# A change to a kernel

A Trainium2 kernel in Tile for eight cores. Each change is traced through the code before it is run; then its result is given, and at the end why.

## The inputs

From the reference program:

~~~python
kernel_name = 'mk_adaln_d1_jaxref_r8_442876'
~~~

The reference program's inputs, by name, type and shape, before any split over the cores:

~~~text
L0_attn_X: bfloat16 [4, 1024, 128]
L0_attn_Wq: bfloat16 [128, 128]
L0_attn_bq: bfloat16 [128]
L0_attn_Wk: bfloat16 [128, 128]
L0_attn_bk: bfloat16 [128]
L0_attn_Wv: bfloat16 [128, 128]
L0_attn_bv: bfloat16 [128]
L0_attn_Wo: bfloat16 [128, 128]
L0_attn_bo: bfloat16 [128]
L0_ffn_Wqkv: bfloat16 [6, 128, 3072]
L0_ffn_q_scale: bfloat16 [6, 64]
L0_ffn_k_scale: bfloat16 [6, 64]
L0_ffn_Wo: bfloat16 [6, 1024, 128]
L0_ffn_ln_g: bfloat16 [6, 128]
L0_ffn_ln_b: bfloat16 [6, 128]
L0_ffn_W1: bfloat16 [6, 128, 682]
L0_ffn_b1: bfloat16 [6, 682]
L0_ffn_W2: bfloat16 [6, 341, 128]
L0_ffn_b2: bfloat16 [6, 128]
L0_c: bfloat16 [4, 128]
L0_wmod: bfloat16 [128, 768]
~~~

## The kernel

This version passes the check below. Parts that the changes do not touch are left out, as marked.

~~~python
import numpy as np
import ml_dtypes
import concourse.bass as bass
from concourse import mybir
AF = mybir.ActivationFunctionType
ALU = mybir.AluOpType
bf = mybir.dt.bfloat16
f32 = mybir.dt.float32
T = 512
H = 34
W = H + T
NEG = -1e30
# ... lines 13 to 16 left out
def _tables():
    half = np.arange(0, 64, 2, dtype=np.float64)
    inv = 1.0 / 10000.0 ** (half / 64)
    base = (half + 0.4 * 64) / (1.4 * 64)
    t = np.arange(-H, T, dtype=np.float64)
    ang = inv[:, None] * t[None, :]
    sc = base[:, None] ** ((t[None, :] - 239.0) / 16.0)
    tabs = np.stack([np.cos(ang) * sc, np.sin(ang) * sc, np.cos(ang) / sc, np.sin(ang) / sc])
    tabs = np.tile(tabs, (1, 4, 1)).transpose(1, 0, 2)
    kk = (np.arange(128) % 64)[:, None]
    a = np.arange(96)[None, :]
    m = np.where((kk <= a) & (a <= kk + 32), 0.0, NEG)
    mask = m
    a = np.arange(33)[None, :]
# ... lines 31 to 49 stand in the diff
    b = ml_dtypes.bfloat16
# ... lines 51 to 57 stand in the diff
    nc = tc.nc
# ... lines 59 to 68 stand in the diff
    flag_d = nc.inline_tensor(flag_np, name="k_flag")
    X = ins["L0_attn_X"].rearrange("b s d -> (b s) d")
    with (
        tc.sbuf_pool(name="wts", bufs=1) as wp,
        tc.sbuf_pool(name="keep", bufs=1) as kp,
        tc.psum_pool(name="big", bufs=3) as big,
        tc.psum_pool(name="small", bufs=2) as small,
    ):
        def bigt(name):
            return big.tile([128, 2, 512], f32, name=name, tag="big")
        def smallt(name, shape=(128, 512), dt=f32):
            return small.tile(list(shape), dt, name=name, tag="small")
        A.preload_act_table_set(LN_SET)
        sp, gq = nc.sync, nc.gpsimd
        stream = tc.sbuf_pool(name="st2", bufs=2)
        s2 = stream.__enter__()
# ... lines 85 to 91 stand in the diff
        R = prep.tile([128, 128], bf, name="R")
        R2 = prep.tile([128, 128], bf, name="R2")
        c_b = prep.tile([128, 1], bf, name="c_b")
        ones32 = prep.tile([128, 32], bf, name="ones32")
        wpad = prep.tile([128, 2, 4, 4, 32], bf, name="wpad")
# ... lines 97 to 101 left out
        sp.dma_start(out=Xt[:, 0:4, :], in_=X[bass.ds(pid * 512, 512), :].rearrange("(p t) d -> p t d", t=4))
        nc.scalar.dma_start(out=cst[:, 0:128], in_=cst_d[:, 0:128])
        sp.dma_start(out=wmod[:], in_=ins["L0_wmod"][:, :])
        nc.scalar.dma_start(
            out=Xt[:, 4:8, :],
            in_=X[bass.ds((pid // 2) * 1024 + (1 - odd) * 512, 512), :].rearrange("(p t) d -> p t d", t=4),
        )
        for i, nm in ((1, "Wk"), (0, "Wq"), (2, "Wv"), (3, "Wo")):
            sp.dma_start(out=wat[:, i, :], in_=ins["L0_attn_" + nm][:, :])
        nc.scalar.dma_start(out=cst[:, 128:], in_=cst_d[:, 128:])
# ... lines 112 to 121 stand in the diff
            rows[name] = o
            o += n
            if n0 is None:
                return R[o - n : o, :]
            return R2[o - n - n0 : o - n0, :]
        b1 = ins["L0_ffn_b1"]
        for nm in ("bq", "bk"):
            src = ins["L0_attn_" + nm].rearrange("(u g e) -> u g e", u=4, g=4)
            gq.dma_start(out=put(nm, 4).rearrange("u (g e) -> u g e", g=4)[:, :, 0:8], in_=src)
        gq.dma_start(out=put("bo", 1), in_=ins["L0_attn_bo"].rearrange("(o d) -> o d", o=1))
        gq.dma_start(out=bv_row[:], in_=ins["L0_attn_bv"].rearrange("(o d) -> o d", o=1))
# ... lines 133 to 140 stand in the diff
        wo_all = wp.tile([128, 6, 8, 128], bf, name="wo_all")
        w1_all = wp.tile([128, 6, 682], bf, name="w1_all")
        w2_all = wp.tile([128, 6, 3, 128], bf, name="w2_all")
        wqk = []
        def load_wqk(l):
            t_ = wp.tile([128, 2048], bf, name="wstage", bufs=1)
            sp.dma_start(out=t_[:], in_=ins["L0_ffn_Wqkv"][l, :, 0:2048])
            t2_ = wp.tile([128, 2, 4, 2, 4, 32], bf, name="wqk", bufs=3)
# ... lines 149 to 154 left out
        sp.dma_start(out=w1_all[:], in_=ins["L0_ffn_W1"].rearrange("l d f -> d l f"))
        load_wqk(0)
        sp.dma_start(out=wv_all[:], in_=ins["L0_ffn_Wqkv"][:, :, 2048:3072].rearrange("l d f -> d l f"))
        sp.dma_start(out=wo_all[:], in_=ins["L0_ffn_Wo"].rearrange("l (c p) d -> p l c d", p=128))
        for l in range(6):
            sp.dma_start(out=w2_all[:, l, 0:2, :], in_=ins["L0_ffn_W2"][l, 0:256, :].rearrange("(c p) d -> p c d", p=128))
        sp.dma_start(out=w2_all[0:85, :, 2, :], in_=ins["L0_ffn_W2"][:, 256:341, :].rearrange("l p d -> p l d"))
        sp.dma_start(out=put("lng", 6), in_=ins["L0_ffn_ln_g"][:, :])
        sp.dma_start(out=put("lnb", 6), in_=ins["L0_ffn_ln_b"][:, :])
        sp.dma_start(out=put("b2", 6), in_=ins["L0_ffn_b2"][:, :])
        for nm, src in (("qs", "L0_ffn_q_scale"), ("ks", "L0_ffn_k_scale")):
            for ab in range(2):
                dst = put(f"{nm}{ab}", 6)
                for g in range(4):
                    sp.dma_start(out=dst[:, 32 * g : 32 * g + 32], in_=ins[src][:, 32 * ab : 32 * ab + 32])
        for c in range(3):
            for nm, off in (("b1a", 0), ("b1g", 341)):
                n = min(128, 341 - c * 128)
                sp.dma_start(out=put(f"{nm}{c}", 6)[:, 0:n], in_=b1[:, off + c * 128 : off + c * 128 + n])
# ... lines 174 to 176 left out
        eps = kp.tile([128, 1], f32, name="eps")
# ... lines 178 to 182 left out
        def token_norm(m):
            ks = slice(4 * m, 4 * m + 4)
# ... lines 185 to 188 left out
            A.activation(rs[:, ks], mv[:, ks, 1], AF.Ln, bias=eps[:])
            A.activation(rs[:, ks], rs[:, ks], AF.Exp, scale=-0.5)
            for k in range(4 * m, 4 * m + 4):
                V.tensor_scalar(xn[:, k, :], Xt[:, k, :], mv[:, k, 0:1], rs[:, k : k + 1], op0=ALU.subtract, op1=ALU.mult)
        vec = kp.tile([128, nrows], f32, name="vec")
# ... lines 194 to 199 left out
        ones1 = kp.tile([1, 128], bf, name="ones1")
        V.memset(ones1[:], 1.0)
        nqs = kp.tile([128, 12], f32, name="nqs")
        def modulation(mp, c_col, wmod_, mod_):
            e_ = mp.tile([128, 1], f32, name="e_")
            A.activation(e_[:], c_col, AF.Exp, scale=-1.0)
# ... lines 206 to 217 left out
            V.tensor_reduce(mod_[:], ps[:], op=ALU.add, axis=mybir.AxisListType.X)
# ... lines 219 to 221 left out
            ab_ = mp.tile([128, 2], f32, name="ab")
# ... lines 223 to 228 left out
        mod = kp.tile([128, 6], f32, name="mod")
        gabo = kp.tile([128, 1], f32, name="gabo")
        modulation(prep, c_b[:], wmod, mod)
        token_norm(0)
        ps = smallt("ps_vec0", (128, 128), bf)
# ... lines 234 to 237 left out
        X1 = kp.tile([128, T], f32, name="X1res")
        rall = kp.tile([128, 6 * 64], f32, name="rall")
        rng_a = kp.tile([128, 2, 3, 2], f32, name="rng_a")
        with tc.sbuf_pool(name="att", bufs=1) as ap, tc.sbuf_pool(name="attp", bufs=4) as app:
# ... lines 242 to 270 left out
            def proj_k(u, m):
                ps = smallt("ps_k")
                PE.matmul(ps[:], wpad[:, 1, u].rearrange("d g e -> d (g e)"), hT[:, 512 * m : 512 * m + 512], start=True, stop=True)
                if u == m == 0:
                    A.activation(KT[:, u, 512 * m : 512 * m + 512], ps[:], AF.Identity, bias=vcol("bk", u))
# ... lines 276 to 288 left out
            def busy(ps, n, cols=512):
                for _ in range(n):
                    PE.matmul(ps, ident, cst[:, 0:cols], start=True, stop=True, skip_group_check=True)
            def scores(h, u, kp_):
                sc = [bigt("sca"), bigt("scb")]
                for kk in range(2):
                    kb = 2 * kp_ + kk
                    for g in range(4):
                        r0 = slice(32 * g, 32 * g + 8)
                        PE.matmul(
                            sc[g // 2][:, g % 2, 256 * kk : 256 * kk + 256],
                            KT[r0, u, 128 * kb : 128 * kb + 128], QT[r0, u, 256 * h : 256 * h + 256],
                            start=True, stop=True, tile_position=(32 * g, 0), skip_group_check=True,
                        )
                for i in range(2):
                    p_ = app.tile([128, 2, 512], bf, name="pm", bufs=6)
                    A.activation(p_[:], sc[i][:], AF.Exp, scale=1.0 / float(np.sqrt(8.0)))
                    pm[h, u, kp_, i] = p_
            def values(h, u, kp_):
                if kp_ == 0:
                    acc[h, u] = smallt("acc", (128, 2, 256))
                for kk in range(2):
                    kb = 2 * kp_ + kk
                    for what in range(2):
                        for g in range(4):
                            PE.matmul(
                                acc[h, u][32 * g : 32 * g + 32, what, :], ones32[:] if what else VA[:, kb, 4 * u + g, :],
                                pm[h, u, kp_, g // 2][:, g % 2, 256 * kk : 256 * kk + 256],
                                start=(kb == 0 and what == 0), stop=(kb == 7), tile_position=(0, 32 * g), skip_group_check=True,
                            )
# ... lines 319 to 341 left out
            def out_b(h):
# ... lines 343 to 348 left out
                else:
                    A.activation(sq0[:, hs], xc[:, hs], AF.Square)
            def out_c(h):
                hs = slice(256 * h, 256 * h + 256)
                ps = smallt("ps_var0", (128, 256))
                PE.matmul(ps[:], mean_w, sq0[:, hs], start=True, stop=True)
                A.activation(lv[:, hs], ps[:], AF.Ln, bias=eps[:])
                A.activation(lv[:, hs], lv[:, hs], AF.Exp, scale=-0.5)
# ... lines 357 to 365 left out
                else:
                    A.copy(xs[64:128, H + 257 : H + T], x[64:128, 256 : T - 1])
            def tables(l):
                TC = TCs[l] = s2.tile([128, 2, 2, W], bf, name="TC")
                TS = TSs[l] = s2.tile([128, 2, 2, W], bf, name="TS")
# ... lines 371 to 376 left out
            every = [kp.tile([128, 8, H], bf, name=f"every{i}") for i in range(2)]
# ... lines 378 to 383 left out
            vt = kp.tile([128, 8, 8, 66], bf, name="V0")
            vh = kp.tile([128, 8, 66], bf, name="VH0")
            flag64 = kp.tile([128, 64], bf, name="flag64")
            with tc.manual_schedule(engines={mybir.EngineType.PE, mybir.EngineType.Activation}):
# ... lines 388 to 392 left out
                scores(*steps[0])
                recs = {}
                for k, (h, u, k_) in enumerate(steps):
                    if k + 1 < 32:
                        scores(*steps[k + 1])
# ... lines 398 to 400 left out
                    values(h, u, k_)
# ... lines 402 to 416 left out
                    if k == 11:
# ... lines 418 to 420 left out
                        lnb_b = kp.tile([128, 6], bf, name="lnb_b")
# ... lines 422 to 457 left out
        with (
            tc.sbuf_pool(name="wk", bufs=3) as wk,
            tc.sbuf_pool(name="wk1", bufs=1) as w1p,
        ):
# ... lines 462 to 470 left out
            def layer(l, x, xs, ev):
# ... lines 472 to 478 left out
                sqs = {}
# ... lines 480 to 482 left out
                def unit(u, w):
                    ps = bigt("ps_qk")
                    busy(ps[:, 0, :], 1)
                    for ab in range(2):
                        PE.matmul(ps[:, ab, :], wview(w, u, ab), xm, start=True, stop=True)
                    e = Es[u, w] = wk.tile([128, 2, 512], bf, name="E", bufs=6)
                    A.copy(e[:], ps[:])
                def square(u, w):
                    e = Es[u, w]
                    sq = sqs[u, w] = wk.tile([128, 2, 512], bf, name="sq", bufs=4)
                    if u in (1, 3):
                        A.activation(sq[:], e[:], AF.Square)
                    else:
                        (V if u == 0 else G).tensor_tensor(sq[:], e[:], e[:], op=ALU.mult)
                t2p = {}
                def rope_pool(w):
                    t2 = t2p[w] = wk.tile([128, 2, 512], bf, name="t2p", bufs=2)
                    for ab in range(2):
                        G.tensor_tensor(t2[:, ab, :], Es[3, w][:, 1 - ab, :], TS[:, w, ab, H:W], op=ALU.mult)
                def rope(u, w):
                    e = Es.pop((u, w))
                    t1 = wk.tile([128, 2, 512], bf, name="t1", tag="t1", bufs=2)
# ... lines 505 to 507 left out
                    else:
                        t2 = wk.tile([128, 2, 512], bf, name="t2", bufs=2)
# ... lines 510 to 512 left out
                def vproj(j):
                    ps = smallt("ps_vj")
                    c0 = 1 if j < 0 else H + 64 * j
                    wv = wv_all[:, l].rearrange("d (a s f) -> d a s f", a=2, s=2)
                    for s in range(2):
                        PE.matmul(ps[64 * s : 64 * s + 64, :], xs[:, c0 : c0 + 64], wv[:, :, s, :], start=True, stop=True, tile_position=(0, 64 * s))
                    pv3 = ps[:].rearrange("p (h d) -> p h d", h=8)
                    if j < 0:
                        A.mul(vh[:, :, 0:64], pv3, flag[:])
# ... lines 522 to 552 stand in the diff
                        nbs = nbss.pop((pp, s))
                        for w in range(2):
                            d_ = dest(u, w)
                            V.tensor_tensor(d_, d_, nbs[:, w : w + 1, :].to_broadcast([128, 2, 512]), op=ALU.mult)
                EH = wk.tile([128, 2, 4, 2, 33], bf, name="EH", bufs=1)
                def halo_unit():
                    psh = bigt("psh")
                    for w in range(2):
                        for u in range(4):
                            for ab in range(2):
                                PE.matmul(psh[:, w, 33 * (2 * u + ab) : 33 * (2 * u + ab) + 33], wview(w, u, ab), xs[:, 1:H], start=True, stop=True)
                    A.copy(EH[:].rearrange("p w u a f -> p w (u a f)"), psh[:, :, 0:264])
                    sqh = wk.tile([128, 2, 4, 2, 33], bf, name="sqh", bufs=1)
# ... lines 566 to 593 stand in the diff
                    t2h = wk.tile([128, 2, 4, 2, 33], bf, name="t2h", bufs=1)
                    for w in range(2):
                        f = slice(32, 33) if w == 0 else slice(0, 33)
                        n = 1 if w == 0 else 33
                        tf = slice(1 + f.start, 1 + f.stop)
                        for ab in range(2):
                            G.tensor_tensor(
                                t1h[:, w, :, ab, f], EH[:, w, :, ab, f], TC[:, w, ab : ab + 1, tf].to_broadcast([128, 4, n]), op=ALU.mult
                            )
                            G.tensor_tensor(
                                t2h[:, w, :, ab, f], EH[:, w, :, 1 - ab, f], TS[:, w, ab : ab + 1, tf].to_broadcast([128, 4, n]), op=ALU.mult
                            )
                        dst = Q[:, :, :, 31:32] if w == 0 else KH[:, :, :, 0:33]
                        G.tensor_tensor(dst, t1h[:, w, :, :, f], t2h[:, w, :, :, f], op=ALU.add)
                def scores(pp, i, nbusy):
                    sc = [bigt("sc0"), bigt("sc1")]
                    busy(sc[0][:, 0, :], nbusy)
                    for c in range(4):
                        for g in range(4):
                            r0 = slice(32 * g, 32 * g + 32)
                            PE.matmul(
                                sc[g // 2][32 * c : 32 * c + 32, g % 2, 0:384].rearrange("p (j q) -> p j q", j=4), ident[r0, r0],
                                (mask if c % 2 == g % 2 else mask_r)[r0, :].unsqueeze(1).to_broadcast([32, 4, 96]),
                                start=True, stop=False, tile_position=(32 * g, 32 * c), skip_group_check=True,
                            )
                    for jj in range(4):
                        j = 4 * i + jj
                        n = 96 if j < 7 else 64
                        for ab in range(2):
                            for s in range(2):
                                for g in range(4):
                                    r0 = slice(32 * g, 32 * g + 32)
                                    PE.matmul(
                                        sc[g // 2][64 * s : 64 * s + 64, g % 2, 96 * jj : 96 * jj + n],
                                        K[r0, 2 * pp + s, ab, 64 * j : 64 * j + 64],
                                        Q[r0, 2 * pp + s, ab, 32 + 64 * j : 32 + 64 * j + n],
                                        start=False, stop=True, tile_position=(32 * g, 64 * s), skip_group_check=True,
                                    )
                    for gp in range(2):
                        p = wk.tile([128, 2, 4, 96], bf, name="P", bufs=8)
                        A.activation(p[:].rearrange("p i j q -> p i (j q)"), sc[gp][:, :, 0:384], AF.Exp, scale=8.0)
                        P[pp, i, gp] = p
                def pblk(pp, g, j):
                    return P[pp, j // 4, g // 2][:, g % 2, j % 4, :]
                PH = wk.tile([128, 4, 2, 33], bf, name="PH", bufs=2)
                def halo_scores(pp):
                    sc = [bigt("sch0"), bigt("sch1")]
                    for g in range(4):
                        PE.matmul(sc[g // 2][:, g % 2, 0:33], ident, mask_h[:, 0:33], start=True, stop=False, skip_group_check=True)
                    for ab in range(2):
                        for s in range(2):
                            for g in range(4):
                                r0 = slice(32 * g, 32 * g + 32)
                                PE.matmul(
                                    sc[g // 2][64 * s : 64 * s + 33, g % 2, 0:33],
                                    KH[r0, 2 * pp + s, ab, 0:33], Q[r0, 2 * pp + s, ab, 31:64],
                                    start=False, stop=True, tile_position=(32 * g, 64 * s), skip_group_check=True,
                                )
                    for gp in range(2):
                        A.activation(PH[:, 2 * gp : 2 * gp + 2, pp, :], sc[gp][:, :, 0:33], AF.Exp, scale=8.0)
                attns = {}
                def values(t, pp):
                    if pp == 0:
                        attns[t] = wk.tile([128, 16, 64], bf, name="attn", tag="attn", bufs=4)
                    pv = bigt("pv")
                    def mm(s, out, lt, rh, pos, start=False):
                        PE.matmul(out, lt, rh, start=start, stop=True, tile_position=pos, skip_group_check=True)
                    for s in range(2):
                        hs = slice(64 * s, 64 * s + 64)
                        mm(s, pv[:, s, 260:261], ident[hs, :], cst[hs, 0:1], (64 * s, 0), True)
                    for j, dq, q0, q1 in ((2 * t, 0, 0, 96), (2 * t + 1, 64, 0, 64), (2 * t - 1, 0, 64, 96)):
                        for g in range(4):
                            hh = 4 * pp + g
                            for s in range(2):
                                hs = slice(64 * s, 64 * s + 64)
                                out = pv[dq : dq + q1 - q0, s, 65 * g : 65 * g + 65]
                                if j < 0:
                                    hs = slice(64 * s, 64 * s + 33)
                                    mm(s, out, PH[hs, g, pp, 1:33], vh[hs, hh, 0:65], (64 * s, 0))
                                else:
                                    mm(s, out, pblk(pp, g, j)[hs, q0:q1], vt[hs, j, hh, 0:65], (64 * s, dq))
                    pv4 = pv[:, :, 0:260].rearrange("p s (g d) -> p s g d", g=4)
                    b0 = 64 * l + 16 * t + 8 * pp
                    rec = rall[:, b0 : b0 + 8].rearrange("p (s g) -> p s g", s=2)
                    V.reciprocal(rec, pv4[:, :, :, 64])
                    V.tensor_tensor(
                        attns[t][:, 8 * pp : 8 * pp + 8, :].rearrange("p (s g) d -> p s g d", s=2),
                        pv4[:, :, :, 0:64], rec.unsqueeze(3).to_broadcast([128, 2, 4, 64]), op=ALU.mult,
                    )
                def flip(t, pp):
                    ps = smallt("ps_at", (128, 4, 128), bf)
                    at = attns[t][:].rearrange("p h d -> p (h d)")
                    for c in range(4):
                        PE.transpose(ps[:, c, :], at[:, 512 * pp + 128 * c : 512 * pp + 128 * c + 128], ident)
                    A.copy(attnT[:, 4 * pp : 4 * pp + 4, 128 * t : 128 * t + 128], ps[:])
                x1 = s2.tile([128, T], f32, name="x1", bufs=1)
                xs2 = s2.tile([128, T], bf, name="xs2", bufs=1)
                def query_m1():
                    nh = bigt("nh")
                    for k2 in (0, 4):
                        for pp in range(2):
                            for g in range(4):
                                for s in range(2):
                                    h0 = 64 * s
                                    col = 2 * pp + g // 2
                                    q0 = 64 * (g % 2)
                                    p1 = PH[h0 : h0 + 33, g, pp, 0:1]
                                    lt = vh[h0 : h0 + 33, 4 * pp + g, 0:64] if k2 == 0 else flag64[h0 : h0 + 33, :]
                                    PE.matmul(nh[q0 : q0 + 64, s, k2 + col : k2 + col + 1], lt, p1, start=True, stop=True, tile_position=(h0, q0), skip_group_check=True)
                    rh = wk.tile([128, 2, 4], f32, name="rh", bufs=1)
                    V.tensor_scalar(rh[:], nh[:, :, 4:8], 1e-30, None, op0=ALU.max)
                    V.reciprocal(rh[:], rh[:])
                    aTh = wk.tile([128, 4, 2], bf, name="aTh", bufs=1)
                    V.tensor_tensor(aTh[:].rearrange("p c s -> p s c"), nh[:, :, 0:4], rh[:], op=ALU.mult)
                    return aTh
                def wo_m1(aTh):
                    ps = smallt("ps_wh", (128, 1))
                    for c in range(8):
                        pp, s, gg = c // 4, (c // 2) % 2, c % 2
                        PE.matmul(ps[:], wo_all[:, l, c, :], aTh[:, 2 * pp + gg, s : s + 1], start=(c == 0), stop=(c == 7))
# ... lines 714 to 719 left out
                def wo_half(hf):
                    c0, c1 = 256 * hf, 256 * hf + 256
                    ps = smallt("ps_wo", (128, 256))
                    for c in range(4, 8):
                        PE.matmul(ps[:], wo_all[:, l, c, :], attnT[:, c, c0:c1], start=(c == 4), stop=(c == 7))
                    V.tensor_tensor(x1[:, c0:c1], ps[:], x1[:, c0:c1], op=ALU.add)
                    d1 = min(c1, T - 1)
                    A.copy(xs2[64:128, c0 + 1 : d1 + 1], x1[64:128, c0:d1])
                    V.tensor_copy(xs2[0:64, c0:c1], x1[0:64, c0:c1])
                xnew = s2.tile([128, T], f32, name="x")
                xsn = s2.tile([128, W], bf, name="xs") if l < 5 else None
                hn = wk.tile([128, T], bf, name="hn", tag="hn", bufs=1)
                lnsq = wk.tile([128, T], bf, name="lnsq", tag="lnsq", bufs=1)
                lnv = wk.tile([128, T], f32, name="lnv", tag="lnv", bufs=1)
                def ln(hf):
                    hs = slice(256 * hf, 256 * hf + 256)
                    ps = smallt("ps_xc", (128, 256))
                    PE.matmul(ps[:], center, xs2[:, hs], start=True, stop=True)
                    A.activation(lnsq[:, hs], ps[:], AF.Square)
                    pv_ = bigt("ps_var")
                    busy(pv_[:, 0, :], 2)
                    PE.matmul(pv_[:, 0, 0:256], mean_w, lnsq[:, hs], start=True, stop=True)
                    A.activation(lnv[:, hs], pv_[:, 0, 0:256], AF.Ln, bias=eps[:])
                    A.activation(lnv[:, hs], lnv[:, hs], AF.Exp, scale=-0.5)
                    V.tensor_tensor(hn[:, hs], ps[:], lnv[:, hs], op=ALU.mult)
                def ff_up(hn):
                    us, pss = [], []
                    for c in range(3):
                        n = min(128, 341 - 128 * c)
                        ps = bigt("ps_f")
                        busy(ps[:, 0, :], 4 if c == 0 else 0)
# ... lines 751 to 753 left out
                        gl = wk.tile([128, T], bf, name="gl", bufs=3)
                        A.activation(gl[0:n, :], ps[0:n, 1, :], AF.Gelu, bias=vcol(f"b1g{c}", l)[0:n])
                        uu = wk.tile([128, T], bf, name="uu", bufs=3)
# ... lines 757 to 759 left out
                def ff_down(us):
                    ps = smallt("ps_w2")
                    busy(ps[:], 2)
# ... lines 763 to 773 left out
                    if l < 5:
                        A.copy(xsn[64:128, H + 1 : H + T], xnew[64:128, 0 : T - 1])
# ... lines 776 to 778 left out
                with tc.manual_schedule(engines={E_.PE, E_.Activation, E_.DVE}):
                    unit(0, 0)
                    square(0, 0)
                    unit(0, 1)
                    square(0, 1)
                    unit(1, 0)
                    unit(1, 1)
# ... lines 786 to 797 stand in the diff
                    unit(3, 0)
                    rope_pool(0)
                    vproj(1)
                    spread(0, nn0, 2)
                    rope(1, 1)
                    unit(3, 1)
                    rope_pool(1)
                    square(3, 0)
                    square(3, 1)
                    scale(0)
                    vproj(2)
                    vproj(3)
                    scores(0, 0, 0)
# ... lines 811 to 845 stand in the diff
                    aTh = query_m1()
                    flip(0, 1)
                    values(3, 1)
                    wo_m1(aTh)
                    wo_half(0)
                    flip(3, 1)
# ... lines 852 to 856 left out
                    A.preload_act_table_set("gelu_and_others")
                    us = ff_up(hn)
                    if l < 5:
                        A.preload_act_table_set(LN_SET)
# ... lines 861 to 866 left out
            fin = wk.tile([128, 514], bf, name="fin", tag="attn", bufs=4)
            lo_, hi_ = float(2.0**-96), float(2.0**96)
            nr = 6 * 64
            ok = wk.tile([128, nr], f32, name="ok", tag="t1", bufs=2)
            V.tensor_scalar(ok[:], rall[:], lo_, None, op0=ALU.is_ge)
            V.scalar_tensor_tensor(ok[:], rall[:], hi_, ok[:], op0=ALU.is_le, op1=ALU.mult)
            okr = kp.tile([128, 2], f32, name="okr")
# ... lines 874 to 876 left out
            V.tensor_reduce(okr[:, 0:1], ok[:], op=ALU.min, axis=mybir.AxisListType.X)
            oka = kp.tile([128, 2, 3, 2], f32, name="oka")
            V.tensor_scalar(oka[:, :, :, 0:1], rng_a[:, :, :, 0:1], hi_, None, op0=ALU.is_le)
            V.tensor_scalar(oka[:, :, :, 1:2], rng_a[:, :, :, 1:2], lo_, None, op0=ALU.is_ge)
            V.tensor_reduce(okr[:, 1:2], oka[:], op=ALU.min, axis=mybir.AxisListType.XYZ)
            V.tensor_scalar(okr[:], okr[:], -1.0, 1.0, op0=ALU.mult, op1=ALU.add)
            V.tensor_tensor(fin[:, 512:514], okr[:], okr[:], op=ALU.max)
            y = wk.tile([128, T], bf, name="y", tag="attn", bufs=4)
# ... lines 885 to 890 left out
            allv = w1p.tile([128, 8, 514], bf, name="allv", tag="attnT")
            with tc.collective(replica_groups=GROUPS, shared_outs=[allv[:]], sems=1) as cc:
                cc.remote_dma_broadcast_einops(allv[:], fin[:], remote_sem=cc.sems[0], repeat="R p f -> S p R f")
                cc.wait_inc(cc.sems[0], 16, acquire=[allv[:]])
            nc.sync.dma_start(
# ... lines 896 to 902 stand in the diff
            V.tensor_scalar(bad_i[:], bad_f[:], 0.0, None, op0=ALU.is_gt)
        stream.__exit__(None, None, None)
        bad = nc.values_load(bad_i[0:1, 0:1], min_val=0, max_val=1)
        def ln_cols(pool, src, n, out_f32):
            xb = pool.tile([128, n], bf, name="ln_xb")
            V.tensor_copy(xb[:], src)
            pm_ = smallt("ln_mean", (128, n))
            PE.matmul(pm_[:], mean_w, xb[:], start=True, stop=True)
            V.tensor_tensor(out_f32, src, pm_[:], op=ALU.subtract)
            sq_ = pool.tile([128, n], bf, name="ln_sq")
            A.activation(sq_[:], out_f32, AF.Square)
            pv_ = smallt("ln_var", (128, n))
            PE.matmul(pv_[:], mean_w, sq_[:], start=True, stop=True)
            r_ = pool.tile([128, n], f32, name="ln_r")
            A.activation(r_[:], pv_[:], AF.Ln, bias=eps[:])
            A.activation(r_[:], r_[:], AF.Exp, scale=-0.5)
            V.tensor_tensor(out_f32, out_f32, r_[:], op=ALU.mult)
        def softmax_rows(pool, s_, n, scale, h, width):
            m_ = pool.tile([128, 1], f32, name="m_")
            V.tensor_reduce(m_[:], s_, op=ALU.max, axis=mybir.AxisListType.XY if n > 1 else mybir.AxisListType.X)
            V.tensor_scalar(m_[:], m_[:], -scale, None, op0=ALU.mult)
            p_ = pool.tile([128, width], bf, name="p_")
            A.activation(p_[:].rearrange("q (n k) -> q n k", n=n) if n > 1 else p_[:], s_, AF.Exp, bias=m_[:], scale=scale)
            return p_
        def again():
            with tc.sbuf_pool(name="again", bufs=1) as r1, tc.sbuf_pool(name="again2", bufs=2) as r2:
                slow = r1.tile([128, 448], bf, name="slow")
                sp.dma_start(out=slow[:], in_=slow_d[:, :])
                same = slow[:, 320:448]
                wat_ = r1.tile([128, 4, 128], bf, name="wat_")
                for i, nm in enumerate(("Wq", "Wk", "Wv", "Wo")):
                    sp.dma_start(out=wat_[:, i, :], in_=ins["L0_attn_" + nm][:, :])
                wmod_ = r1.tile([128, 768], bf, name="wmod_")
                sp.dma_start(out=wmod_[:], in_=ins["L0_wmod"][:, :])
                bvr = r1.tile([1, 128], bf, name="bvr")
                sp.dma_start(out=bvr[:], in_=ins["L0_attn_bv"].rearrange("(o d) -> o d", o=1))
# ... lines 939 to 986 left out
                with tc.For_i(0, 4, 1) as b:
                    sp.dma_start(out=c_b[:], in_=ins["L0_c"][bass.ds(b, 1), :].rearrange("o d -> d o"))
                    V.tensor_copy(c_f[:], c_b[:])
                    modulation(r1, c_f[:], wmod_, mod_)
                    sp.dma_start(out=Xt_[:], in_=X[bass.ds(b * 1024, 1024), :].rearrange("(k p) d -> p k d", p=128))
# ... lines 992 to 995 left out
                    for m in range(2):
                        cs = slice(512 * m, 512 * m + 512)
# ... lines 998 to 1000 left out
                    for m in range(2):
                        cs = slice(512 * m, 512 * m + 512)
# ... lines 1003 to 1012 left out
                    with tc.For_i(0, 8, 1) as t:
                        qb = r2.tile([128, 4, 128], bf, name="qb")
                        V.tensor_copy(qb[:], QT_[:, :, bass.ds(t * 128, 128)])
                        for u in range(4):
                            for g in range(4):
                                r0 = slice(32 * g, 32 * g + 8)
                                s_ = bigt("s_")
                                for m in range(2):
                                    PE.matmul(
                                        s_[:, m, :], qb[r0, u, :], KT_[r0, u, 512 * m : 512 * m + 512],
                                        start=True, stop=True, tile_position=(32 * g, 0),
                                    )
                                p_ = softmax_rows(r2, s_[:], 2, 1.0 / float(np.sqrt(8.0)), 4 * u + g, 1024)
# ... lines 1026 to 1047 left out
                    for m in range(2):
                        cs = slice(512 * m, 512 * m + 512)
# ... lines 1050 to 1054 left out
                    with tc.For_i(0, 6, 1) as l:
                        sp.dma_start(out=wst[:], in_=ins["L0_ffn_Wqkv"][bass.ds(l, 1), :, 0:2048].rearrange("o d f -> (o d) f"))
# ... lines 1057 to 1072 left out
                        for w, nm in ((0, "qs"), (1, "ks")):
                            c0 = H + 160
# ... lines 1075 to 1080 left out
                        with tc.For_i(0, 8, 1) as t:
# ... lines 1082 to 1120 left out
                            for u in range(4):
                                for g in range(4):
                                    hd = 4 * u + g
                                    r0 = slice(32 * g, 32 * g + 32)
# ... lines 1125 to 1198 left out
~~~

## The check

Each version is built for the chip and then run in the instruction-level simulator with its race detector on. The run must end, and the outputs must be finite and agree with the reference within bounds. A version can fail by a data race, a semaphore race, a deadlock, NaN or inf, wrong values, a read of memory that it has not written, or a refusal by the build. The simulator fills memory that was never written with NaN and refuses most reads of bytes that still belong to an earlier tile. Tile gives a tile its slot at its first write; tiles of one tag take their slots in the order in which the code first writes them, while other ready work may be reordered; a deadlock over slots is found when the kernel is built.

## Change 1, to the kernel above

~~~diff
--- before.py
+++ after.py
@@ -31,19 +31,15 @@
     m = np.where((kk < 33) & (kk - 32 <= a) & (a <= kk), 0.0, NEG)
     mask_h = np.tile(m, (1, 2))
     grp = np.arange(128) // 32
-    sel = np.zeros((128, 4, 16))
-    for w in range(2):
-        for s in range(2):
-            for g in range(4):
-                sel[grp == g, w * 2 + s, w * 8 + s * 4 + g] = 1.0
+    sel = np.zeros((128, 32))
+    sel[np.arange(128), grp] = 1.0
+    selb = np.zeros((128, 128))
+    for c in range(4):
+        for g in range(4):
+            selb[32 * c + g, grp == g] = 1.0
     cst = np.concatenate(
-        [np.eye(128), mask, mask_h, sel.reshape(128, 64), np.full((128, 128), 1.0 / 128), np.eye(128) - 1.0 / 128, np.roll(mask, 32, axis=0)], axis=1
+        [np.eye(128), mask, mask_h, sel, np.full((128, 128), 1.0 / 128), np.eye(128) - 1.0 / 128, np.roll(mask, 32, axis=0), selb], axis=1
     )
-    selb = np.zeros((16, 4, 128))
-    for w in range(2):
-        for s in range(2):
-            for g in range(4):
-                selb[w * 8 + s * 4 + g, w * 2 + s, grp == g] = 1.0
     q, k = np.arange(128)[:, None], np.arange(160)[None, :]
     ok = (q <= k) & (k <= q + 32)
     slow = np.concatenate([np.where(ok & (k >= 32), 0.0, NEG), np.where(ok, 0.0, NEG), 1.0 * (grp[:, None] == grp[None, :])], axis=1)
@@ -51,7 +47,6 @@
     return (
         np.ascontiguousarray(tabs.astype(b)),
         np.ascontiguousarray(cst.astype(b)),
-        np.ascontiguousarray(selb.reshape(16, 512).astype(b)),
         np.ascontiguousarray(slow.astype(b)),
     )
 def kernel(tc, ins, outs):
@@ -59,10 +54,9 @@
     V, A, G, PE = nc.vector, nc.scalar, nc.gpsimd, nc.tensor
     pid = nc.partition_id()
     odd = pid % 2
-    tabs_np, cst_np, selb_np, slow_np = _tables()
+    tabs_np, cst_np, slow_np = _tables()
     tabs_d = nc.inline_tensor(tabs_np, name="k_tabs")
     cst_d = nc.inline_tensor(cst_np, name="k_cst")
-    selb_d = nc.inline_tensor(selb_np, name="k_selb")
     slow_d = nc.inline_tensor(slow_np, name="k_slow")
     flag_np = np.zeros((8, 128), np.float32)
     flag_np[1::2] = 1.0
@@ -85,7 +79,7 @@
         early = tc.sbuf_pool(name="early", bufs=1)
         prep = early.__enter__()
         Xt = prep.tile([128, 8, 128], bf, name="Xt")
-        cst = kp.tile([128, 128 + 96 + 66 + 64 + 256 + 96], bf, name="cst")
+        cst = kp.tile([128, 128 + 96 + 66 + 32 + 256 + 96 + 128], bf, name="cst")
         wat = prep.tile([128, 4, 128], bf, name="wat")
         wmod = prep.tile([128, 768], bf, name="wmod")
         bv_row = prep.tile([1, 128], bf, name="bv_row")
@@ -112,10 +106,11 @@
         ident = cst[:, 0:128]
         mask = cst[:, 128:224]
         mask_h = cst[:, 224:290]
-        sel = cst[:, 290:354].rearrange("p (k m) -> p k m", k=4)
-        mean_w = cst[:, 354:482]
-        center = cst[:, 482:610]
-        mask_r = cst[:, 610:706]
+        sel = cst[:, 290:322]
+        mean_w = cst[:, 322:450]
+        center = cst[:, 450:578]
+        mask_r = cst[:, 578:674]
+        selb = cst[:, 674:802]
         rows, o, n0 = {}, 0, None
         def put(name, n):
             nonlocal o
@@ -133,8 +128,6 @@
         n0 = o
         tabs = kp.tile([128, 4, W], bf, name="tabs")
         sp.dma_start(out=tabs[:], in_=tabs_d[:, :, :])
-        selb = kp.tile([16, 4, 128], bf, name="selb")
-        sp.dma_start(out=selb[:], in_=selb_d[:, :].rearrange("k (w m) -> k w m", w=4))
         flag = kp.tile([128, 1], f32, name="flag")
         gq.dma_start(out=flag[:], in_=flag_d[bass.ds(pid, 1), :].rearrange("o p -> p o"))
         wv_all = wp.tile([128, 6, 1024], bf, name="wv_all")
@@ -522,31 +515,34 @@
                     else:
                         A.copy(vt[:, j, :, 0:64], pv3)
                 def norms(pp):
-                    ssp = smallt("ssp", (16, 512))
-                    for s in range(2):
+                    ssp = smallt("ssp")
+                    for ab in range(2):
                         for w in range(2):
-                            for ab in range(2):
+                            for s in range(2):
+                                c0 = 32 * (2 * w + s)
                                 PE.matmul(
-                                    ssp[:], sel[:, 2 * w + s, :], sqs[2 * pp + s, w][:, ab, :],
-                                    start=(s == 0 and w == 0 and ab == 0), stop=(s == 1 and w == 1 and ab == 1),
+                                    ssp[c0 : c0 + 32, :], sel, sqs[2 * pp + s, w][:, ab, :],
+                                    start=(ab == 0), stop=(ab == 1), tile_position=(0, c0), skip_group_check=True,
                                 )
                     return ssp
                 def norms2(ssp):
-                    mx = wk.tile([16, 512], f32, name="mx", bufs=1)
+                    mx = wk.tile([128, 512], f32, name="mx", bufs=1)
                     V.tensor_scalar(mx[:], ssp[:], 1e-24, None, op0=ALU.max)
                     A.activation(mx[:], mx[:], AF.Ln, scale=float(2.0**32))
-                    nn = wk.tile([16, 512], bf, name="nn", bufs=2)
+                    nn = wk.tile([128, 512], bf, name="nn", bufs=2)
                     A.activation(nn[:], mx[:], AF.Exp, scale=-0.5)
                     return nn
                 nbss = {}
                 def spread(pp, nn, nbusy):
+                    nbt = [bigt("nb0"), bigt("nb1")]
+                    busy(nbt[0][:, 0, :], nbusy)
                     for s in range(2):
-                        nb = bigt("nb")
-                        busy(nb[:, 0, :], nbusy)
                         for w in range(2):
-                            PE.matmul(nb[:, w, :], selb[:, 2 * w + s, :], nn[:], start=True, stop=True)
+                            r0 = slice(64 * w + 32 * s, 64 * w + 32 * s + 32)
+                            PE.matmul(nbt[s][:, w, :], selb[r0, :], nn[r0, :], start=True, stop=True, tile_position=(r0.start, 0))
+                    for s in range(2):
                         nbs = nbss[pp, s] = wk.tile([128, 2, 512], bf, name="nbs", bufs=3)
-                        A.mul(nbs[:], nb[:], float(2.0**16))
+                        A.mul(nbs[:], nbt[s][:], float(2.0**16))
                 def scale(pp):
                     for s in range(2):
                         u = 2 * pp + s
@@ -566,28 +562,32 @@
                     G.tensor_tensor(sqh[:], EH[:], EH[:], op=ALU.mult)
                     return sqh
                 def halo_norm(sqh):
-                    ssh = smallt("ssh", (16, 2, 33))
+                    ssh = smallt("ssh", (128, 2, 33))
+                    for pp in range(2):
+                        for ab in range(2):
+                            for w in range(2):
+                                for s in range(2):
+                                    c0 = 32 * (2 * w + s)
+                                    PE.matmul(
+                                        ssh[c0 : c0 + 32, pp, :], sel, sqh[:, w, 2 * pp + s, ab, :],
+                                        start=(ab == 0), stop=(ab == 1), tile_position=(0, c0), skip_group_check=True,
+                                    )
+                    mxh = wk.tile([128, 2, 33], f32, name="mxh", bufs=1)
+                    V.tensor_scalar(mxh[:], ssh[:], 1e-24, None, op0=ALU.max)
+                    A.activation(mxh[:], mxh[:], AF.Ln, scale=float(2.0**32))
+                    nnh = wk.tile([128, 2, 33], bf, name="nnh", bufs=1)
+                    A.activation(nnh[:], mxh[:], AF.Exp, scale=-0.5)
+                    return nnh
+                def halo_scale(nnh):
+                    nbh = [bigt("nbh0"), bigt("nbh1")]
+                    nbhs = wk.tile([128, 2, 4, 33], bf, name="nbhs", bufs=1)
                     for pp in range(2):
                         for s in range(2):
                             for w in range(2):
-                                for ab in range(2):
-                                    PE.matmul(
-                                        ssh[:, pp, :], sel[:, 2 * w + s, :], sqh[:, w, 2 * pp + s, ab, :],
-                                        start=(s == 0 and w == 0 and ab == 0), stop=(s == 1 and w == 1 and ab == 1),
-                                    )
-                    mxh = wk.tile([16, 2, 33], f32, name="mxh", bufs=1)
-                    V.tensor_scalar(mxh[:], ssh[:], 1e-24, None, op0=ALU.max)
-                    A.activation(mxh[:], mxh[:], AF.Ln, scale=float(2.0**32))
-                    nnh = wk.tile([16, 2, 33], bf, name="nnh", bufs=1)
-                    A.activation(nnh[:], mxh[:], AF.Exp, scale=-0.5)
-                    return nnh
-                def halo_scale(nnh):
-                    nbh = smallt("nbh", (128, 2, 4, 33))
-                    for w in range(2):
-                        for u in range(4):
-                            PE.matmul(nbh[:, w, u, :], selb[:, 2 * w + u % 2, :], nnh[:, u // 2, :], start=True, stop=True)
-                    nbhs = wk.tile([128, 2, 4, 33], bf, name="nbhs", bufs=1)
-                    A.mul(nbhs[:], nbh[:], float(2.0**16))
+                                r0 = slice(64 * w + 32 * s, 64 * w + 32 * s + 32)
+                                PE.matmul(nbh[s][:, w, 33 * pp : 33 * pp + 33], selb[r0, :], nnh[r0, pp, :], start=True, stop=True, tile_position=(r0.start, 0))
+                    for s in range(2):
+                        A.mul(nbhs[:, :, s:4:2, :], nbh[s][:, :, 0:66].rearrange("p w (u f) -> p w u f", u=2), float(2.0**16))
                     for ab in range(2):
                         G.tensor_tensor(EH[:, :, :, ab, :], EH[:, :, :, ab, :], nbhs[:], op=ALU.mult)
                     t1h = wk.tile([128, 2, 4, 2, 33], bf, name="t1h", bufs=1)
@@ -786,12 +786,12 @@
                     rope(0, 0)
                     square(1, 0)
                     unit(2, 0)
-                    square(2, 0)
                     square(1, 1)
                     unit(2, 1)
-                    square(2, 1)
                     rope(0, 1)
                     ss0 = norms(0)
+                    square(2, 0)
+                    square(2, 1)
                     sqh = halo_unit()
                     nn0 = norms2(ss0)
                     rope(1, 0)
@@ -811,35 +811,35 @@
                     rope(2, 0)
                     ss1 = norms(1)
                     scores(0, 1, 0)
+                    vproj(4)
                     rope(2, 1)
                     nn1 = norms2(ss1)
+                    vproj(5)
                     rope(3, 0)
                     nnh = halo_norm(sqh)
-                    vproj(4)
+                    spread(1, nn1, 0)
                     halo_scale(nnh)
                     rope(3, 1)
                     values(1, 0)
-                    spread(1, nn1, 0)
-                    vproj(5)
+                    vproj(6)
                     scale(1)
+                    vproj(7)
                     values(2, 0)
-                    vproj(6)
-                    vproj(7)
+                    scores(1, 0, 0)
+                    values(3, 0)
+                    scores(1, 1, 0)
+                    vproj(0)
+                    vproj(-1)
                     flip(1, 0)
                     halo_scores(0)
-                    values(3, 0)
-                    vproj(0)
-                    vproj(-1)
                     flip(2, 0)
-                    scores(1, 0, 0)
+                    halo_scores(1)
+                    flip(3, 0)
                     values(0, 0)
-                    scores(1, 1, 0)
-                    flip(3, 0)
-                    halo_scores(1)
+                    values(1, 1)
                     flip(0, 0)
-                    values(1, 1)
+                    values(2, 1)
                     wo_first()
-                    values(2, 1)
                     flip(1, 1)
                     values(0, 1)
                     flip(2, 1)
@@ -896,7 +896,7 @@
                 out=outs[0].rearrange("b s d -> (b s) d").rearrange("(r p t) d -> p r (t d)", r=8, p=128), in_=allv[:, :, 0:512]
             )
             ps = smallt("ps_bad", (1, 8, 2))
-            PE.matmul(ps[:], cst[:, 354:355], allv[:, :, 512:514], start=True, stop=True)
+            PE.matmul(ps[:], cst[:, 322:323], allv[:, :, 512:514], start=True, stop=True)
             bad_f = kp.tile([1, 1], f32, name="bad_f")
             V.tensor_reduce(bad_f[:], ps[:], op=ALU.max, axis=mybir.AxisListType.XY)
             bad_i = kp.tile([1, 1], mybir.dt.int32, name="bad_i")
~~~

### Trace

1. The diff in order.
 - `_tables`: `sel` becomes [128,32], `selb` becomes [128,128] and joins `cst`; the separate 16-row `selb` output is dropped.
 - `kernel`: `selb_d` is dropped, with a three-way unpack. The `cst` tile width and the slices of `sel`, `mean_w`, `center`, `mask_r`, `selb` move. The `selb` tile and its DMA go.
 - `norms`: `ssp` has 128 partitions (tag "small"), written by column tiles; `mx` and `nn` have 128 rows.
 - `spread`: two "big" tiles `nb0`, `nb1`, with row-tiled matmuls.
 - `halo_norm`, `halo_scale`: `ssh`, `mxh`, `nnh` have 128 rows; `nbh` goes from one small tile to two big ones; `nbhs` is written in two strided halves.
 - Layer schedule: `square(2,*)` moves after `norms(0)`; vproj, spread, values, scores, flip and halo_scores are reordered.
 - Tail: `cst[:, 322:323]`.

2. Constant layout. Concatenated widths: 128+96+66+32+128+128+96+128 = 802. The tile has 128+96+66+32+256+96+128 = 802. Offsets: 290, 322, 450, 578, 674, 802, and the slices match in concatenation order (sel, mean, center, rolled mask, selb). The DMA `cst[:, 128:]` from `cst_d[:, 128:]` writes the new `selb` columns. `cst[:, 322:323]` is the first column of 1/128, as 354 was. `busy` reads columns 0 to 511, all loaded. The `selb` tile took 1024 bytes per partition and `cst` grows by 192 bytes, so space shrinks. `mx`, `nn`, `mxh` and `nnh` keep their free size, and a tile reserves its bytes on all partitions anyway. Closed by the sums.

3. `norms`. For w=0, s=0: c0=0; w=0, s=1: 32; w=1, s=0: 64; w=1, s=1: 96. The stationary operand is [128,32] and the output is `ssp[c0:c0+32, :]` with `tile_position=(0, c0)`, so output start and column tile agree. Does one group's `start` destroy another? The Trainium skill's PSUM page says the flag clears the bank only over the quadrants written. Each of the four groups owns one quadrant: ab=0 starts it and ab=1 adds. Column tiles of one bank on different quadrants may write together. Closed.

4. Are rows of `ssp` left unwritten, since only four per quadrant matter? `sel` has 32 columns, 28 of them zero, so rows c0+4 to c0+31 are written with 0. Then `max` gives 1e-24, the scaled Ln argument is about 4.3e-15, and the result is about 1.5e7, finite. `selb[32*c+g, grp==g]` is 1 and the other 28 rows of the block are 0, so these values contribute 0 with no NaN. Row 32c+g of `nn` is the norm of group g for c = 2w+s, and `spread` takes r0 = 64w+32s = 32(2w+s). The values equal the old ones.

5. `spread` and the row tiles. Two unordered TensorE writes from different row tiles of one tiling mode into one bank × quadrant collide, as the PSUM page warns. The tile is [128,2,512] f32, one bank per w. Rows 0 go to nb0 bank 0, rows 64 to nb0 bank 1, rows 32 to nb1 bank 0, rows 96 to nb1 bank 1: four different banks. `busy` writes nb0 bank 0 with all 128 rows just before the row-0 tile; it uses row group 0 as well, so that pair is not disjoint row tiles running side by side. The order s=0,w=0 then s=0,w=1 never returns to a bank. Both operands start at r0. Closed.

6. `halo_norm`. `ssh` is 66 floats per partition, one bank. For pp=0 all eight matmuls finish their ab=0 and ab=1 passes before pp=1's `start` clears the quadrant bits. Would pp=0 sums be lost? Only bits are cleared, and no pp=0 addition follows. Closed by the pp-outer loop.

7. `halo_scale`. `nbh[s][:, w, 33*pp : 33*pp+33]` gives each (s,w) bank one row tile, for pp=0 and pp=1 alike, on disjoint columns with `start=True, stop=True`. Columns 0 to 65 of both banks are written before `A.mul` reads `[:, :, 0:66]`. Its view is [128,2,2,33]; `nbhs[:, :, s:4:2, :]` takes units s and s+2, which is 2pp+s, also [128,2,2,33]. The two halves fill `nbhs` before GpSimd reads it, and GpSimd touches SBUF only. Closed.

8. `sq` slots, bufs=4. First writes now run (0,0),(0,1),(1,0),(1,1), then `norms(0)`, then (2,0),(2,1),(3,0),(3,1). The new `norms` reads all four tiles again at ab=1, so no slot frees before its end. With the old order the fifth tile, (1,1), would have waited for (0,0), held by a matmul group that itself needs (1,1): a cycle. The diff moves `square(2,0)` after `norms(0)`, so the fifth tile waits only on earlier code. `norms(1)` follows squares (3,0) and (3,1). Closed by the move.

9. PSUM slots. Big has 3 slots of two banks. `spread` holds two, read by its own `A.mul`s; `halo_scale` then holds two, likewise read inside the function; `scores` and `values` release within themselves. PE and ACT are both in code order, so each slot wait points backward. Small has 2: `ss1` is live from `norms(1)` to `norms2(ss1)`, with one `vproj(4)` between, which takes the other slot and is drained by its own copy. `vproj(5)` comes after `norms2(ss1)`. For `ss0` only big tiles and squares lie between. No cycle.

10. Other tags. `nbs` bufs=3: the fourth comes in `spread(1)`, after `scale(0)` has read the first two. `nn` bufs=2 and `mx` bufs=1 are read before reuse. `P` has 8 for eight tiles per layer. `attn` is first written in the order t=1,2,3,0, four slots, as before.

11. Producers before readers in the new schedule.
 - `values(1,0)` reads vt 2,3,1: done by then.
 - `values(2,0)` reads 4,5,3: vproj 4 and 5 precede, and `scores(0,1,0)` precedes.
 - `values(3,0)` reads 6,7,5: vproj 6 and 7 precede.
 - `values(0,0)` reads 0,1,-1: vproj(0), vproj(-1) and `halo_scores(0)` precede.
 - `scores(1,*)` follows `scale(1)`, which follows `spread(1)` and `rope(3,1)`.
 - `halo_scores` for both pp follow `halo_scale`.
 - `values(1,1)` and `values(2,1)` follow both `scores(1,*)`.
 - `wo_first` follows all four `flip(t,0)`. Its body is left out, but its position after `flip(0,0)` is kept.
 Every vproj from -1 to 7 still occurs once.

12. Remaining doubt: omitted lines might name an old offset or `selb`. Printed users (`mean_w`, `center`, `mask_r`) go through names. No fault stands. The riskiest new access is the row-tiled writing in `spread` and `halo_scale`, closed by one row tile per bank; next is the `sq` reuse, closed by the moved squares. The forecast is a pass.

Verdict before the run: it passes the check (chance of passing: 85 in 100).

### Result

The version passed the check.

## Why change 1 passed

A near version deadlocked:

~~~text
concourse.bass_interp.DeadlockException: Deadlock detected!
Tile wstage_3694 (needed by I-3695, InstDMACopy from kernel.py::140) is waiting for a slot of tag 'wstage' (without tag= or offset=, a tile's tag is its name) of pool 'wts' (bufs=1); all of that tag's slots are held by wstage_2584.
Tile TC_3742 (needed by I-3744, InstTensorScalarPtr from kernel.py::366) is waiting for a slot of tag 'TC' (without tag= or offset=, a tile's tag is its name) of pool 'st2' (bufs=2); all of that tag's slots are held by TC_2632, TC_774.
[cut]
~~~

From that version to this one:

~~~diff
--- before.py
+++ after.py
@@ -580,11 +580,13 @@
                     return nnh
                 def halo_scale(nnh):
-                    nbh = smallt("nbh", (128, 2, 4, 33))
-                    for w in range(2):
-                        for u in range(4):
-                            r0 = slice(64 * w + 32 * (u % 2), 64 * w + 32 * (u % 2) + 32)
-                            PE.matmul(nbh[:, w, u, :], selb[r0, :], nnh[r0, u // 2, :], start=True, stop=True, tile_position=(r0.start, 0))
+                    nbh = [bigt("nbh0"), bigt("nbh1")]
                     nbhs = wk.tile([128, 2, 4, 33], bf, name="nbhs", bufs=1)
-                    A.mul(nbhs[:], nbh[:], float(2.0**16))
+                    for pp in range(2):
+                        for s in range(2):
+                            for w in range(2):
+                                r0 = slice(64 * w + 32 * s, 64 * w + 32 * s + 32)
+                                PE.matmul(nbh[s][:, w, 33 * pp : 33 * pp + 33], selb[r0, :], nnh[r0, pp, :], start=True, stop=True, tile_position=(r0.start, 0))
+                    for s in range(2):
+                        A.mul(nbhs[:, :, s:4:2, :], nbh[s][:, :, 0:66].rearrange("p w (u f) -> p w u f", u=2), float(2.0**16))
                     for ab in range(2):
                         G.tensor_tensor(EH[:, :, :, ab, :], EH[:, :, :, ab, :], nbhs[:], op=ALU.mult)
@@ -785,10 +787,10 @@
                     square(1, 0)
                     unit(2, 0)
-                    square(2, 0)
                     square(1, 1)
                     unit(2, 1)
-                    square(2, 1)
                     rope(0, 1)
                     ss0 = norms(0)
+                    square(2, 0)
+                    square(2, 1)
                     sqh = halo_unit()
                     nn0 = norms2(ss0)
~~~

The place most easily broken is the reuse of the four `sq` slots (`bufs=4`). The new `norms` runs `for ab in range(2)` outermost, so all four of `sqs[0,w]` and `sqs[1,w]` are read again at ab=1, and no slot is certain to be free before the ab=1 pass. In the near version the schedule wrote `square(2, 0)` before `square(1, 1)`, and `square(2, 1)` also before `ss0 = norms(0)`. First writes then run (0,0), (0,1), (1,0), (2,0), and (1,1) is the fifth. It needs a slot whose tile `norms(0)` still has to read, while `norms(0)` needs (1,1). The four slots are held and the order is manual on PE, ACT and DVE, so this is a cycle. The rule comes from the checker's slot order plus the code.

Here `square(2, 0)` and `square(2, 1)` stand after `ss0 = norms(0)`, so the four live squares are exactly those `norms(0)` reads.

The message shown names `wstage` and `TC`, later tiles stuck behind a stalled layer; no printed line names `sq`, so the cycle is read from the code. The other hunk replaces a one-bank `nbh`, written by four row tiles, which the PSUM page of the Trainium skill forbids concurrently; no run shows that fault by itself.

On a chip. No chip run of this version is shown, and a pass in the simulator leaves that open.

The trace in hindsight. The forecast was right. Step 8 decided it: the old order makes (1,1) the fifth `sq` tile, and the move removes the cycle. Its "With the old order the fifth tile, (1,1), would have waited for (0,0), held by a matmul group" is right for the new `norms`; the before kernel used s outermost, so (0,0) and (0,1) were released before (1,1) was needed, and that protected the passing kernel. One wording there is too strong: "no slot frees before its end". The slot of (0,0) can free after the fifth of the eight matmuls, the first at ab=1, which is still after the ab=0 read of (1,1), so the cycle stands. Step 5 closes the row-tile question with four separate banks, recounted as correct. Step 11 rests on left-out lines for `wo_first`. The pass settles the build's view of slots and of step 9's PSUM waits.

To carry over. When a loop reorder makes a matmul group re-read every tile of a `bufs=4` tag at its end, check that no fifth tile of that tag is written ahead of that group in the scheduled order.
